# A change to a kernel

A Trainium2 kernel in raw Bass. Each change is traced through the code before it is run; then its result is given, and at the end why.

## The inputs

From the reference program:

~~~python
kernel_name = 'mk_dlrm_tower_d1_rec_r8_5b49fd'
~~~

The reference program's inputs, by name, type and shape:

~~~text
dense_ctx: float32 [512, 16]
ids: int32 [512, 32]
tbl_0: float32 [12500, 64]
tbl_1: float32 [125000, 64]
tbl_2: float32 [1000, 64]
tbl_3: float32 [12500, 64]
tbl_4: float32 [125000, 64]
tbl_5: float32 [1250, 64]
tbl_6: float32 [12500, 64]
tbl_7: float32 [1250, 64]
tbl_8: float32 [12500, 64]
tbl_9: float32 [125000, 64]
tbl_10: float32 [1250, 64]
tbl_11: float32 [1000, 64]
tbl_12: float32 [1000, 64]
tbl_13: float32 [1000, 64]
tbl_14: float32 [12500, 64]
tbl_15: float32 [1000, 64]
tbl_16: float32 [1250, 64]
tbl_17: float32 [1250, 64]
tbl_18: float32 [12500, 64]
tbl_19: float32 [1250, 64]
tbl_20: float32 [12500, 64]
tbl_21: float32 [1000, 64]
tbl_22: float32 [1250, 64]
tbl_23: float32 [1250, 64]
tbl_24: float32 [12500, 64]
tbl_25: float32 [1000, 64]
tbl_26: float32 [1000, 64]
tbl_27: float32 [1000, 64]
tbl_28: float32 [1250, 64]
tbl_29: float32 [1000, 64]
tbl_30: float32 [1000, 64]
tbl_31: float32 [1000, 64]
W_top1: float32 [272, 512]
b_top1: float32 [512]
W_top2: float32 [512, 256]
b_top2: float32 [256]
W_top3: float32 [256, 1]
L0_rec_W0: float32 [128, 1024]
L0_rec_b0: float32 [128]
L0_rec_W1: float32 [128, 2048]
L0_rec_b1: float32 [128]
L0_rec_W2: float32 [128, 2048]
L0_rec_b2: float32 [128]
~~~

## The kernel

This version passes the check below. Parts that the changes do not touch are left out, as marked.

~~~python
from contextlib import ExitStack
import concourse.bass as bass
from concourse import mybir
FP32 = mybir.dt.float32
INT32 = mybir.dt.int32
ALU = mybir.AluOpType
ACT = mybir.ActivationFunctionType
B, NF, K = 512, 32, 64
C = 64
P = 128
DENSE = 16
BANK = 512
GROUPS = B // P
TILES = 8
SMP = 2 * TILES
STEPS = B // SMP
IN_GROUP = P // SMP
QUARTERS = 4
FQ = NF // QUARTERS
PAIRS_OF_STEPS = STEPS // 2
LOOKUP_PAIRS = PAIRS_OF_STEPS - QUARTERS
PF = NF // 2
E8 = PF // 2
WIDE, TOP, LOW, CROSS = E8 * NF, E8 * PF, E8 * E8, E8 * PF
ONE, X_ALL = 0, 1
WIDE_A = X_ALL + NF
LOW_A = WIDE_A + WIDE
CR = LOW_A + LOW
TOP_B = CR + CROSS
LOW_B = TOP_B + TOP
X_A2 = LOW_B + LOW
COLS = X_A2 + PF
PAIRCOLS = X_A2 - WIDE_A
TW = PF + WIDE + LOW
A_FROM, B_FROM = X_ALL + PF, CR
BLOCKS = ((WIDE_A, 0, E8, 0, NF), (LOW_A, E8, E8, E8, E8), (CR, E8, E8, PF, PF),
          (TOP_B, PF, E8, PF, PF), (LOW_B, PF + E8, E8, PF + E8, E8))
NCH = PAIRCOLS // P
LOT = 4
LOTS = 2 * NCH
LOTS_AFTER = {0: 0, 1: 1, 3: 2, 4: 3, 6: 4}
H_AFTER = {2: (0,), 4: (1,), 5: (2,), 7: (3, 4)}
H1_ORDER = (2, 3, 0, 1)
SLOTS = 4
NS = 1 + NF
G1COLS, G0COLS = PF * SMP, NS * SMP // 4
KEEP = G1COLS + G0COLS
EARLY_GROUPS = GROUPS - 1
EARLY = EARLY_GROUPS * NF * C // KEEP
def dlrm_tower(nc, dense_ctx, ids, tables, W_top1, b_top1, W_top2, b_top2, W_top3,
               W0, b0, W1, b1, W2, b2, y_out):
    ctx = ExitStack()
    with ctx:
        def sb(name, shape, dt=FP32):
            return ctx.enter_context(nc.sbuf_tensor(name, shape, dt))
        def ps(name, shape):
            return ctx.enter_context(nc.psum_tensor(name, shape, FP32))
        def sem(name):
            return ctx.enter_context(nc.semaphore(name))
        XCOLS, PCOLS = GROUPS * NF * C, TILES * COLS
        xp = sb("xp", [P, XCOLS + 2 * PCOLS])
        X_rows = xp[:, 0:XCOLS].rearrange("p (u s) -> p u s", s=C)
        PX = [xp[:, XCOLS + e * PCOLS:XCOLS + (e + 1) * PCOLS].rearrange("p (t c) -> p t c", t=TILES)
              for e in range(2)]
        T_flat = sb("T_sb", [P, SMP * PF * NF])
        T_sb = T_flat[:, :].rearrange("p (h t z y) -> p h t z y", h=2, t=TILES, z=PF)
        PT = sb("PT", [P, SLOTS, BANK])
        E_q = sb("E_q", [P, FQ, K])
        H_sb = sb("H_sb", [P, BANK])
        H_T = sb("H_T", [P, TILES, C])
# ... lines 71 to 74 left out
        V_T = sb("V_T", [P, 4, P])
        b1_all = sb("b1_all", [P, C])
        W0T = sb("W0T", [P, NCH, C])
# ... lines 78 to 80 left out
        ident = sb("ident", [P, P])
# ... lines 82 to 97 left out
        W0_sym = T_flat[0:C, 7168:7168 + PAIRCOLS]
# ... lines 99 to 110 left out
        kept_out = nc.dram_tensor("kept_out", [STEPS, P, KEEP], FP32, kind="Internal").ap()
        psT = ps("psT", [P, 4, BANK])
        psP = ps("psP", [P, 2, BANK])
        psH = ps("psH", [P, BANK])
# ... lines 115 to 117 left out
        w0_in, w1_in, w2_in = sem("w0_in"), sem("w1_in"), sem("w2_in")
# ... lines 119 to 122 left out
        w0_sym = sem("w0_sym")
        zb_ready = sem("zb_ready")
        w_tr = sem("w_tr")
        w_evac = sem("w_evac")
        first_rows = [sem(f"first_rows{q}") for q in range(QUARTERS)]
        rows_in = sem("rows_in")
        lookups_begun = sem("lookups_begun")
        x_tr = sem("x_tr")
        x_evac = sem("x_evac")
        blocks_0 = sem("blocks_0")
        px_ready = sem("px_ready")
        px_used = sem("px_used")
        p_tr = sem("p_tr")
        lot_evac = [sem(f"lot_evac{k}") for k in range(2)]
        p_used = sem("p_used")
        h_evac = sem("h_evac")
        h_tr = sem("h_tr")
        ht_ready = sem("ht_ready")
        t_ready = sem("t_ready")
        a_evac = sem("a_evac")
        b_evac = sem("b_evac")
        mirrored = sem("mirrored")
        g1_kept = sem("g1_kept")
        g0_evac = sem("g0_evac")
        kept_sent = sem("kept_sent")
        kept_free = sem("kept_free")
        turns = sem("turns")
        g2_ready = sem("g2_ready")
        g2_evac = sem("g2_evac")
# ... lines 152 to 154 left out
        h1_ready, h1_evac = sem("h1_ready"), sem("h1_evac")
        h2_ready, h2_evac = sem("h2_ready"), sem("h2_evac")
        y_ready, y_evac, y_sent = sem("y_ready"), sem("y_evac"), sem("y_sent")
        W_BANKS = 4 + 4 + 4 + 3
        SMALL = 13
        block = ctx.enter_context(nc.Block())
        @block.sync
        def _(sp):
            sp.dma_start(ids_0[:, :], ids[0:P, :]).then_inc(ids0_in, 16)
            sp.dma_start(W1_raw.rearrange("p i z -> p (i z)"), W1).then_inc(w1_in, 16)
            sp.dma_start(W0_raw.rearrange("p i z -> p (i z)"), W0).then_inc(w0_in, 16)
            sp.dma_start(W2_raw.rearrange("p i z -> p (i z)"), W2).then_inc(w2_in, 16)
            sp.dma_start(d_raw, dense_ctx.rearrange("(g p) d -> p g d", p=P)).then_inc(w2_in, 16)
            sp.dma_start(b1_all[:, :], b1[0:C].unsqueeze(0).broadcast_to([P, C])).then_inc(b1_in, 16)
            for r in (slice(0, C), slice(C, P)):
                sp.dma_start(b0_col[r, :], b0[0:C].unsqueeze(1)).then_inc(small_in, 16)
                sp.dma_start(zb[r, 0:1], b0[C:P].unsqueeze(1)).then_inc(small_in, 16)
                sp.dma_start(zb[r, 1:2], b1[C:P].unsqueeze(1)).then_inc(small_in, 16)
            sp.dma_start(zb[:, 2:3], b2.unsqueeze(1)).then_inc(small_in, 16)
            sp.dma_start(Wt1[:, :, :], W_top1[0:2 * P, :].rearrange("(a p) n -> p a n", p=P)).then_inc(small_in, 16)
            sp.dma_start(Wt1d[:, :], W_top1[2 * P:2 * P + DENSE, :]).then_inc(small_in, 16)
            sp.dma_start(Wt2[:, :, :], W_top2.rearrange("(a p) n -> p a n", p=P)).then_inc(small_in, 16)
            sp.dma_start(Wt3[:, :], W_top3.rearrange("(a p) o -> p (a o)", p=P),
                         allow_slow_non_contiguous=True).then_inc(small_in, 16)
            sp.dma_start(bt1[:, :], b_top1.rearrange("(m p) -> p m", p=P),
                         allow_slow_non_contiguous=True).then_inc(small_in, 16)
            sp.dma_start(bt2[:, :], b_top2.rearrange("(m p) -> p m", p=P),
                         allow_slow_non_contiguous=True).then_inc(small_in, 16)
            sp.sem_inc(kept_free, 2)
            def send(n, e):
                sp.wait_ge(g1_kept, n + 1)
                sp.dma_start(kept_out[bass.ds(n, 1), :, :].rearrange("a p c -> (a p) c"), kept[:, e, :])\
                  .then_inc(kept_sent, 16)
                sp.wait_ge(kept_sent, 16 * (n + 1))
                sp.sem_inc(kept_free, 1)
            def fetch(n0, n1):
                sp.dma_start(G01[:, n0:n1, :], kept_out[n0:n1].rearrange("n p c -> p n c")).then_inc(g01_in, 16)
            early_pairs = EARLY_GROUPS * QUARTERS
            with sp.Fori(0, early_pairs) as r:
                for e in range(2):
                    send(2 * r + e, e)
            sp.wait_ge(px_ready, 2 * early_pairs)
            fetch(0, EARLY)
            with sp.Fori(early_pairs, PAIRS_OF_STEPS - 1) as r:
                for e in range(2):
                    send(2 * r + e, e)
            send(STEPS - 2, 0)
            sp.wait_ge(px_ready, STEPS)
            sp.wait_ge(px_used, STEPS - 1)
            fetch(EARLY, STEPS - 1)
            send(STEPS - 1, 1)
            fetch(STEPS - 1, STEPS)
            sp.wait_ge(y_evac, 1)
            sp.dma_start(y_out.rearrange("b o -> o b"), y_sb).then_inc(y_sent, 16)
            sp.wait_ge(y_sent, 16)
        @block.gpsimd
        def _(pool):
            nc.gpsimd.memset(ident[:, :], 0.0).then_inc(identity, 1)
            pool.wait_ge(identity, 1)
            nc.gpsimd.affine_select(out=ident[:, :], in_=ident[:, :], compare_op=ALU.not_equal, fill=1.0,
                                    base=0, pattern=[[-1, P]], channel_multiplier=1).then_inc(identity, 1)
            pool.wait_ge(ids0_in, 16)
            for z in range(NF):
                nc.gpsimd.indirect_dma_start(
                    out=E_0[:, z, :], out_offset=None, in_=tables[z],
                    in_offset=bass.IndirectOffsetOnAxis(ap=ids_0[:, z:z + 1], axis=0),
                ).then_inc(first_rows[z // FQ], 16)
            def lookups(g, q):
                pool.wait_ge(x_tr, QUARTERS * g + q)
                pool.sem_inc(lookups_begun, 1)
                if q == 0:
                    pool.dma_start(ids_g[:, :], ids[bass.ds(g * P, P), :]).then_inc(idsg_in, 16)
                    pool.wait_ge(idsg_in, 16 * g)
                    pool.sem_inc(lookups_begun, 1)
                for z in range(FQ * q, FQ * q + FQ):
                    nc.gpsimd.indirect_dma_start(
                        out=E_q[:, z - FQ * q, :], out_offset=None, in_=tables[z],
                        in_offset=bass.IndirectOffsetOnAxis(ap=ids_g[:, z:z + 1], axis=0),
                    ).then_inc(rows_in, 16)
            with pool.Fori(1, GROUPS) as g:
                for q in range(QUARTERS):
                    lookups(g, q)
        @block.tensor
        def _(pe):
            mm = nc.tensor.matmul
            def transposed_to(out, rows, first, eye):
                n = rows.shape[1]
                return mm(out[first:first + n], rows, eye, start=True, stop=True, tile_position=(0, first))
            def x_transposes(rows, bank):
                for a in range(FQ):
                    for h in range(2):
                        last = transposed_to(psP[:, bank, C * a:C * a + C], rows[:, a, :], C * h,
                                             ident[:, C * h:C * h + C])
                last.then_inc(x_tr, 1)
            def lot_transposes(m, e, c, lot):
                if c:
                    pe.wait_ge(lot_evac[lot], NCH * m + c)
                c0 = WIDE_A + P * c
                for a in range(LOT):
                    last = nc.tensor.transpose(psP[:, lot, P * a:P * a + P],
                                               PX[e][:, lot * LOT + a, c0:c0 + P], ident[:, :])
                last.then_inc(p_tr, 1)
            def h_matmuls(m, e, c):
                k = 2 * c
                for lot in range(2):
                    pe.wait_ge(lot_evac[lot], NCH * m + c + 1)
                for lot in range(2):
                    last = mm(psH[C * lot:C * lot + C, :], W0T[:, c, :],
                              PT[:, (LOTS * e + k + lot) % SLOTS, :],
                              start=(c == 0), stop=(c == NCH - 1), tile_position=(0, C * lot))
                last.then_inc(p_used, 1)
            def h_transposes(m):
                pe.wait_ge(h_evac, m + 1)
                for a in range(LOT):
                    last = nc.tensor.transpose(psT[:, 0, P * a:P * a + P], H_sb[:, P * a:P * a + P],
                                               ident[:, :])
                last.then_inc(h_tr, 1)
            count = [0]
            def next_bank():
                k = count[0]
                count[0] += 1
                if k >= 4:
                    pe.wait_ge(w_evac, k - 3)
                return psT[:, k % 4, :]
            pe.wait_ge(identity, 2)
            pe.wait_ge(w1_in, 16)
            def rows_to_xt(q):
                pe.wait_ge(first_rows[q], 16 * FQ)
                if q >= 2:
                    pe.wait_ge(x_evac, q - 1)
                x_transposes(E_0[:, FQ * q:FQ * q + FQ, :], q % 2)
# ... lines 286 to 296 left out
            for y in range(0, NF, 8):
                bank = next_bank()
                for a in range(8):
                    for j in range(4):
                        last = transposed_to(bank[:, C * a:C * a + C], W0_raw[:, :, y + a], NF * j, ident[:, C:P])
                last.then_inc(w_tr, 1)
            rows_to_xt(1)
            pe.wait_ge(w2_in, 32)
            for y in range(0, PF, 4):
                bank = next_bank()
                for a in range(4):
                    for part in range(2):
                        last = transposed_to(bank[:, P * a:P * a + P], W2_raw[:, 0:C, PF * part + y + a],
                                             C * part, ident[:, :])
                last.then_inc(w_tr, 1)
            bank = next_bank()
            for g in range(GROUPS):
                last = nc.tensor.transpose(bank[0:DENSE, P * g:P * g + P], d_raw[:, g, :], ident[:, :])
            last.then_inc(w_tr, 1)
            pe.wait_ge(w0_sym, 1)
            bank = next_bank()
            for c in range(NCH):
                last = nc.tensor.transpose(bank[:, C * c:C * c + C], W0_sym[:, P * c:P * c + P], ident[0:C, 0:C])
            last.then_inc(w_tr, 1)
            rows_to_xt(2)
            pe.wait_ge(v_raw, 1)
            bank = next_bank()
            for j in range(4):
                last = transposed_to(bank[:, 0:P], V_raw, NF * j, ident[:, :])
            last.then_inc(w_tr, 1)
            rows_to_xt(3)
            pe.wait_ge(w_evac, W_BANKS)
            for c in range(NCH):
                pe.wait_ge(blocks_0, (1, 1, 2, 3, 4)[c])
                for lot in range(2):
                    lot_transposes(0, 0, c, lot)
                if c:
                    h_matmuls(0, 0, c - 1)
            h_matmuls(0, 0, NCH - 1)
            h_transposes(0)
            pe.wait_ge(px_ready, 1)
            pe.wait_ge(small_in, 16 * SMALL)
            pe.sem_inc(g2_ready, 1)
            def step(n, e, lookups, last_step):
                m, f = n + 1, 1 - e
                if lookups:
                    pe.wait_ge(rows_in, 8 * FQ * (n + 2))
                    pe.wait_ge(lot_evac[1], NCH * (n + 1))
                    x_transposes(E_q, 1)
                pe.wait_ge(ht_ready, 2 * (n + 1))
                pe.wait_ge(g0_evac, n + 1)
                for t in range(TILES):
                    if t >= 2:
                        pe.wait_ge(a_evac, TILES * n + t - 1)
                        pe.wait_ge(b_evac, TILES * n + t - 1)
                    if t != 1:
                        pe.sem_inc(turns, 1)
# ... lines 354 to 364 left out
                    if t in LOTS_AFTER:
                        if t == 0:
                            pe.wait_ge(px_ready, m + 1)
                            if lookups:
                                pe.wait_ge(x_evac, QUARTERS + n // 2 + 1)
                        for lot in range(2):
                            lot_transposes(m, f, LOTS_AFTER[t], lot)
                def g0():
                    pe.wait_ge(g2_evac, n + 1)
                    pe.wait_ge(a_evac, TILES * (n + 1))
                    pe.wait_ge(b_evac, TILES * (n + 1))
                    g2(1)
                    for t in range(TILES):
                        for h in range(2):
                            x = PX[e][C * h:C * h + C, t, ONE:ONE + NS]
                            j, q = t % 4, t // 4
                            last = mm(psT[NF * j:NF * j + NF, 2 + h, NS * q:NS * q + NS], x[:, 1:], x,
                                      start=True, stop=True, tile_position=(C * h, NF * j))
                    last.then_inc(px_used, 1)
                done = [0]
                def g2(count):
                    for z in range(done[0], min(PF, done[0] + count)):
                        if z == E8:
                            pe.wait_ge(mirrored, 2 * (n + 1))
                            pe.sem_inc(turns, 1)
                        for part in range(2):
                            last = mm(psG[C * part:C * part + C, 0:SMP * PF], W1c[:, z, :],
                                      T_sb[:, :, :, z, PF * part:PF * part + PF].rearrange("p h t y -> p (h t) y"),
                                      start=(z == 0), stop=(z == PF - 1), tile_position=(0, C * part))
                        done[0] = z + 1
                        if z == PF - 1:
                            last.then_inc(g2_ready, 1)
                g0()
                if not last_step:
                    g2(2)
                    h_transposes(m)
                g2(PF)
            def pair(r, lookups, last_pair=False):
                step(2 * r, 0, lookups, False)
                step(2 * r + 1, 1, False, last_pair)
            with pe.Fori(0, LOOKUP_PAIRS) as r:
                pair(r, True)
            with pe.Fori(LOOKUP_PAIRS, PAIRS_OF_STEPS - 1) as r:
                pair(r, False)
# ... lines 409 to 430 left out
            last.then_inc(z0_ready, 1)
            def h1_parts(m, first):
                cols = slice(P * m, P * m + P)
                if first:
                    mm(psT[:, m, :], Wt1[:, 1, cols], zB, start=True, stop=False)
                    mm(psT[:, m, :], Wt1d[:, cols], dT[:, :], start=False, stop=False)
                else:
                    mm(psT[:, m, :], Wt1[:, 0, cols], zA, start=False, stop=True).then_inc(h1_ready, 1)
            pe.wait_ge(zb_evac, 1)
            for m in (2, 3):
# ... lines 441 to 458 left out
        def _(act):
            copy = nc.scalar.copy
            k = 0
            def weights():
                act.wait_ge(w_tr, k + 1)
                return psT[:, k % 4, :]
            for z in range(0, PF, 4):
                bank = weights().rearrange("p (a o) -> p a o", a=4)
                copy(W1c[:, z:z + 4, :], bank[:, :, 0:C])
                copy(W1h[:, z:z + 4, :], bank[:, :, C:P]).then_inc(w_evac, 1)
                k += 1
            act.wait_ge(zeroed, 1)
            for y in range(0, NF, 8):
                bank = weights().rearrange("p (a o) -> p a o", a=8)
                for j in range(4):
                    r = slice(NF * j, NF * j + NF)
                    last = copy(W0z[r, y:y + 8, j % 2, :], bank[r])
                last.then_inc(w_evac, 1)
                k += 1
            for y in range(0, PF, 4):
                copy(W2c[:, y:y + 4, :], weights().rearrange("p (a o) -> p a o", a=4)).then_inc(w_evac, 1)
                k += 1
            bank = weights()
            for g in range(GROUPS):
                cols = slice(P * g, P * g + P)
                last = copy(dT[:, cols].rearrange("d (n h t) -> d h n t", h=2, t=TILES),
                            bank[0:DENSE, cols].rearrange("d (h n t) -> d h n t", h=2, t=TILES))
            last.then_inc(w_evac, 1)
            k += 1
            copy(W0T[:, :, :], weights()[:, 0:C * NCH].rearrange("p (c i) -> p c i", i=C)).then_inc(w_evac, 1)
            k += 1
            bank = weights()
            for j in range(4):
                r = slice(NF * j, NF * j + NF)
                last = copy(V_T[r, j, :], bank[r, 0:P])
            last.then_inc(w_evac, 1)
            act.wait_ge(small_in, 16 * SMALL)
            def lot_copy(m, e, c, lot):
                act.wait_ge(p_tr, LOTS * m + 2 * c + lot + 1)
                if not (isinstance(m, int) and m == 0 and c < 2):
                    act.wait_ge(p_used, NCH * m + c - 1)
                copy(PT[:, (LOTS * e + 2 * c + lot) % SLOTS, :], psP[:, lot, :]).then_inc(lot_evac[lot], 1)
            def h_copies(m):
                act.wait_ge(p_used, NCH * (m + 1))
                nc.scalar.activation(H_sb[:, :], psH[:, :], ACT.Identity, bias=b0_col[:, :])\
                    .then_inc(h_evac, 1)
                act.wait_ge(h_tr, m + 1)
                for lot in range(2):
                    copy(H_T[:, LOT * lot:LOT * lot + LOT, :],
                         psT[:, 0, :].rearrange("p (a l i) -> p a l i", l=2, i=C)[:, :, lot, :])\
                        .then_inc(ht_ready, 1)
            for c in range(NCH):
                for lot in range(2):
                    lot_copy(0, 0, c, lot)
            h_copies(0)
            act.sem_inc(g2_evac, 1)
            def step(n, e, last_step):
                act.wait_ge(g2_ready, n + 1)
                act.wait_ge(kept_free, n + 1)
                G1 = kept[:, e, 0:G1COLS].rearrange("p (z h t) -> p h t z", z=PF, h=2)
                own, other = slice(C, P), slice(0, C)
                for t in range(TILES):
                    act.wait_ge(t_ready, TILES * n + t + 1)
                    pair = psT[own, 2 * (t % 2):2 * (t % 2) + 2, :]
                    cross = pair[:, :, 0:CROSS].rearrange("p h (z y) -> p h z y", z=E8)
                    low0 = CROSS + TOP
                    copy(T_sb[other, :, t, E8:PF, PF:NF], cross)
                    copy(T_sb[own, :, t, :, E8:PF], cross.rearrange("p h z y -> p h y z"))
                    copy(T_sb[own, :, t, 0:E8, PF:NF],
                         pair[:, :, CROSS:low0].rearrange("p h (z y) -> p h z y", z=E8))
                    copy(T_sb[own, :, t, E8:PF, PF + E8:NF],
                         pair[:, :, low0:low0 + LOW].rearrange("p h (z y) -> p h z y", z=E8))
                    copy(G1[own, :, t, :], pair[:, :, TW - PF:TW]).then_inc(b_evac, 1)
                    if not last_step and t in LOTS_AFTER:
                        lot_copy(n + 1, 1 - e, LOTS_AFTER[t], 1)
                if not last_step:
                    h_copies(n + 1)
                act.wait_ge(g2_ready, n + 2)
                copy(G2_sb[:, :, bass.ds(n * SMP, SMP)],
                     psG[:, 0:SMP * PF].rearrange("p (s y) -> p y s", y=PF)).then_inc(g2_evac, 1)
            with act.Fori(0, PAIRS_OF_STEPS - 1) as r:
                for e in range(2):
                    step(2 * r + e, e, False)
            step(STEPS - 2, 0, False)
            step(STEPS - 1, 1, True)
            act.wait_ge(zb_ready, 1)
            ident_plus = ACT.Identity
            act.wait_ge(z2_ready, 1)
            nc.scalar.activation(zB, psH[:, :], ident_plus, bias=zb64[:, 2:3]).then_inc(zb_evac, 1)
            act.wait_ge(z1_ready, 1)
            for half in range(2):
                r = slice(C * half, C * half + C)
                cols = slice(B // 2 * half, B // 2 * half + B // 2)
                nc.scalar.activation(zA[C:P, cols], psP[r, 0, 0:B // 2], ident_plus,
                                     bias=zb64[r, 1:2]).then_inc(za_evac, 1)
            act.wait_ge(z0_ready, 1)
            for j in range(4):
                r = slice(C * (j % 2), C * (j % 2) + C)
                nc.scalar.activation(zA[0:C, j:B:4], psT[r, j // 2, 0:P], ident_plus,
                                     bias=zb64[r, 0:1]).then_inc(za_evac, 1)
            for k, m in enumerate(H1_ORDER):
                act.wait_ge(h1_ready, k + 1)
                nc.scalar.activation(h1[:, m, :], psT[:, m, :], ACT.Relu, bias=bt1[:, m:m + 1])\
                    .then_inc(h1_evac, 1)
            act.wait_ge(h2_ready, 1)
            for m in range(2):
                nc.scalar.activation(h2[:, m, :], psP[:, m, :], ACT.Relu, bias=bt2[:, m:m + 1])\
                    .then_inc(h2_evac, 1)
            act.wait_ge(y_ready, 1)
            for g in range(GROUPS):
                cols = slice(P * g, P * g + P)
                last = copy(y_sb[:, cols].rearrange("o (h n t) -> o h n t", h=2, t=TILES),
                            psH[0:1, cols].rearrange("o (n h t) -> o h n t", h=2, t=TILES))
            last.then_inc(y_evac, 1)
        @block.vector
        def _(dve):
            tt = nc.vector.tensor_tensor
            cp = nc.vector.tensor_copy
            nc.vector.memset(V_T[:, :, :], 0.0)
            nc.vector.memset(W0z[:, :, :, :], 0.0).then_inc(zeroed, 1)
            dve.wait_ge(w0_in, 16)
            w0 = W0_raw[0:C, :, :]
            def weights_of(col, z, nz, y, ny, folded, width):
                out = W0_sym[:, col - WIDE_A:col - WIDE_A + nz * width].rearrange("p (z y) -> p z y", z=nz)
                out = out[:, :, width - ny:width] if folded else out[:, :, 0:ny]
                a = w0[:, z:z + nz, y:y + ny]
                if folded:
                    return tt(out, a, w0[:, y:y + ny, z:z + nz].rearrange("p y z -> p z y"), ALU.add)
                return cp(out, a)
            weights_of(WIDE_A, 0, E8, 0, E8, False, NF)
            weights_of(WIDE_A, 0, E8, E8, NF - E8, True, NF)
            weights_of(LOW_A, E8, E8, E8, E8, False, E8)
            weights_of(CR, E8, E8, PF, PF, True, PF)
            weights_of(TOP_B, PF, E8, PF, E8, False, PF)
            weights_of(TOP_B, PF, E8, PF + E8, E8, True, PF)
            weights_of(LOW_B, PF + E8, E8, PF + E8, E8, False, E8).then_inc(w0_sym, 1)
            dve.wait_ge(w2_in, 32)
            dve.wait_ge(b1_in, 16)
            tt(W2_b1, W2_raw, b1_all[:, :].unsqueeze(2).broadcast_to([P, C, NF]), ALU.mult).then_inc(v_products, 1)
            dve.wait_ge(v_products, 1)
            nc.vector.tensor_reduce(V_raw, W2_b1.rearrange("p i z -> p z i"), mybir.AxisListType.X, ALU.add)\
                .then_inc(v_raw, 1)
            dve.wait_ge(small_in, 16 * SMALL)
            nc.vector.tensor_scalar_mul(zb64[:, :], zb[:, :], float(K)).then_inc(zb_ready, 1)
            def x_copy(bank, out):
                cp(out, psP[:, bank, :].rearrange("p (a s) -> p a s", a=FQ)).then_inc(x_evac, 1)
            def xt(first_row, first_tile, z, n):
                return X_rows[:, bass.ds(first_row + z, n), bass.ds(first_tile, TILES)]\
                    .rearrange("p z t -> p t z")
            def outer(e, first_row, first_tile, block, y0, ny):
                col, z, nz, y, width = block
                return tt(PX[e][:, :, col:col + nz * width]
                          .rearrange("p t (z y) -> p t z y", z=nz)[:, :, :, y0 - y:y0 - y + ny],
                          xt(first_row, first_tile, z, nz).unsqueeze(3).broadcast_to([P, TILES, nz, ny]),
                          xt(first_row, first_tile, y0, ny).unsqueeze(2).broadcast_to([P, TILES, nz, ny]),
                          ALU.mult)
            def x_of(e, first_row, first_tile):
                cp(PX[e][:, :, X_ALL:X_ALL + NF], xt(first_row, first_tile, 0, NF))
                return cp(PX[e][:, :, X_A2:COLS], xt(first_row, first_tile, 0, PF))
            def products(e, first_row, first_tile):
                for block in BLOCKS:
                    outer(e, first_row, first_tile, block, block[3], block[4])
                x_of(e, first_row, first_tile).then_inc(px_ready, 1)
            for e in range(2):
                nc.vector.memset(PX[e][:, :, ONE:ONE + 1], 1.0)
            for q in range(QUARTERS):
                dve.wait_ge(x_tr, q + 1)
                x_copy(q % 2, X_rows[:, FQ * q:FQ * q + FQ, :])
                dve.wait_ge(x_evac, q + 1)
                for block in BLOCKS:
                    if block[3] <= FQ * q < block[3] + block[4]:
                        last = outer(0, 0, 0, block, FQ * q, FQ)
                        if q == QUARTERS - 1:
                            last.then_inc(blocks_0, 1)
            x_of(0, 0, 0).then_inc(px_ready, 1)
            dve.sem_inc(g0_evac, 1)
            products(1, 0, TILES)
            def lot_copy(m, e, c):
                dve.wait_ge(p_tr, LOTS * m + 2 * c + 1)
                dve.wait_ge(p_used, NCH * m + c - 1)
                cp(PT[:, (LOTS * e + 2 * c) % SLOTS, :], psP[:, 0, :]).then_inc(lot_evac[0], 1)
            def step(n, e, last_step):
                dve.wait_ge(g2_ready, n + 1)
                dve.wait_ge(kept_free, n + 1)
                G1 = kept[:, e, 0:G1COLS].rearrange("p (z h t) -> p h t z", z=PF, h=2)
                own, other = slice(0, C), slice(C, P)
                for t in range(TILES):
                    dve.wait_ge(t_ready, TILES * n + t + 1)
                    pair = psT[own, 2 * (t % 2):2 * (t % 2) + 2, :]
                    wide = pair[:, :, PF:PF + WIDE].rearrange("p h (z y) -> p h z y", z=E8)
                    cp(T_sb[own, :, t, 0:E8, :], wide)
                    cp(T_sb[other, :, t, :, 0:E8], wide[:, :, :, PF:NF].rearrange("p h z y -> p h y z"))
                    cp(T_sb[own, :, t, E8:PF, E8:PF],
                       pair[:, :, PF + WIDE:TW].rearrange("p h (z y) -> p h z y", z=E8))
                    cp(G1[own, :, t, :], pair[:, :, 0:PF]).then_inc(a_evac, 1)
                    if not last_step and t in LOTS_AFTER:
                        lot_copy(n + 1, 1 - e, LOTS_AFTER[t])
                dve.wait_ge(a_evac, TILES * (n + 1))
                dve.wait_ge(b_evac, TILES * (n + 1))
                T = T_flat[:, :].rearrange("p (s z y) -> p s z y", s=SMP, z=PF)
                for part in range(2):
                    r = slice(C * part, C * part + C)
                    y0, y1, y2 = PF * part, PF * part + E8, PF * part + PF
                    cp(T[r, :, E8:PF, y0:y1], T[r, :, 0:E8, y1:y2].rearrange("p s z y -> p s y z"))\
                        .then_inc(mirrored, 1)
                dve.wait_ge(px_used, n + 1)
                cp(kept[:, e, G1COLS:KEEP].rearrange("p (y h q) -> p h q y", y=NS, h=2),
                   psT[:, 2:4, 0:2 * NS].rearrange("p h (q y) -> p h q y", y=NS)).then_inc(g0_evac, 1)
            def kept_done(n):
                dve.wait_ge(g0_evac, n + 2)
                dve.sem_inc(g1_kept, 1)
            def pair(r, lookups, more):
                first_row = dve.snap(((r + 1) // QUARTERS) * NF) if more else 0
                first_tile = dve.snap(((r + 1) % QUARTERS) * 2 * TILES) if more else 0
                for e in range(2):
                    if lookups and e == 0:
                        dve.wait_ge(x_tr, QUARTERS + r + 1)
                        x_copy(1, X_rows[:, bass.ds((r + QUARTERS) * FQ, FQ), :])
                    step(2 * r + e, e, e == 1 and not more)
                    if more:
                        if lookups and e == 0:
                            dve.wait_ge(x_evac, QUARTERS + r + 1)
                        products(e, first_row, first_tile + TILES * e)
                    kept_done(2 * r + e)
            with dve.Fori(0, LOOKUP_PAIRS) as r:
# ... lines 684 to 687 left out
_TABLES = [f"tbl_{f}" for f in range(NF)]
_INS = ["dense_ctx", "ids", *_TABLES, "W_top1", "b_top1", "W_top2", "b_top2", "W_top3",
        "L0_rec_W0", "L0_rec_b0", "L0_rec_W1", "L0_rec_b1", "L0_rec_W2", "L0_rec_b2"]
def kernel(**inputs):
# ... lines 692 to 697 left out
    for name in _INS:
        a = _np.ascontiguousarray(inputs[name])
        arrays[f"in_{name}"] = a
        aps[name] = nc.dram_tensor(f"in_{name}", a.shape, _mybir.dt.from_np(a.dtype), kind="ExternalInput").ap()
    y = nc.dram_tensor("y", [B, 1], _mybir.dt.float32, kind="ExternalOutput").ap()
# ... lines 703 to 709 left out
~~~

## The check

Each version is built for the chip and then run in the instruction-level simulator with its race detector on. The run must end, and the outputs must be finite and agree with the reference within bounds. A version can fail by a data race, a semaphore race, a deadlock, NaN or inf, wrong values, a read of memory that it has not written, or a refusal by the build. The simulator fills memory that was never written with NaN and refuses most reads of bytes that still belong to an earlier tile.

## Change 1, to the kernel above

~~~diff
--- before.py
+++ after.py
@@ -20,27 +20,32 @@
 PAIRS_OF_STEPS = STEPS // 2
 LOOKUP_PAIRS = PAIRS_OF_STEPS - QUARTERS
 PF = NF // 2
-E8 = PF // 2
-WIDE, TOP, LOW, CROSS = E8 * NF, E8 * PF, E8 * E8, E8 * PF
+E8, E4 = PF // 2, PF // 4
+A_BLOCKS = ((0, E4, 0, NF), (E4, E4, E4, NF - E4), (E8, E4, E8, E8), (E8 + E4, E4, E8 + E4, E4))
+CROSS_BLOCK = (E8, E8, PF, PF)
+B_BLOCKS = tuple((PF + E4 * k, E4, PF + E4 * k, PF - E4 * k) for k in range(4))
+BLOCKS = A_BLOCKS + (CROSS_BLOCK,) + B_BLOCKS
 ONE, X_ALL = 0, 1
-WIDE_A = X_ALL + NF
-LOW_A = WIDE_A + WIDE
-CR = LOW_A + LOW
-TOP_B = CR + CROSS
-LOW_B = TOP_B + TOP
-X_A2 = LOW_B + LOW
+PAIRS = X_ALL + NF
+def columns_of(blocks):
+    return sum(nz * ny for _, nz, _, ny in blocks)
+FIRST = {block: PAIRS + columns_of(BLOCKS[:k]) for k, block in enumerate(BLOCKS)}
+PAIRCOLS = columns_of(BLOCKS)
+X_A2 = PAIRS + PAIRCOLS
 COLS = X_A2 + PF
-PAIRCOLS = X_A2 - WIDE_A
-TW = PF + WIDE + LOW
-A_FROM, B_FROM = X_ALL + PF, CR
-BLOCKS = ((WIDE_A, 0, E8, 0, NF), (LOW_A, E8, E8, E8, E8), (CR, E8, E8, PF, PF),
-          (TOP_B, PF, E8, PF, PF), (LOW_B, PF + E8, E8, PF + E8, E8))
-NCH = PAIRCOLS // P
+TW = PF + columns_of(A_BLOCKS)
+A_FROM, B_FROM = X_ALL + PF, FIRST[CROSS_BLOCK]
+CHUNKS = [(P * c, min(P, PAIRCOLS - P * c)) for c in range(-(-PAIRCOLS // P))]
+NCH = len(CHUNKS)
+LACKS = ((E4, 0, E4), (E8, 0, E8), (E8 + E4, E8, E4))
 LOT = 4
 LOTS = 2 * NCH
 LOTS_AFTER = {0: 0, 1: 1, 3: 2, 4: 3, 6: 4}
 H_AFTER = {2: (0,), 4: (1,), 5: (2,), 7: (3, 4)}
+LOT_0_BY_DVE = (0, 2, 4)
 H1_ORDER = (2, 3, 0, 1)
+LAST_Y = [block for block in BLOCKS if block[2] + block[3] == NF]
+BLOCKS_0_FOR = [sum(FIRST[block] - PAIRS < first + size for block in LAST_Y) for first, size in CHUNKS]
 SLOTS = 4
 NS = 1 + NF
 G1COLS, G0COLS = PF * SMP, NS * SMP // 4
@@ -141,7 +146,7 @@
         t_ready = sem("t_ready")
         a_evac = sem("a_evac")
         b_evac = sem("b_evac")
-        mirrored = sem("mirrored")
+        filled_in = [sem(f"filled_in{k}") for k in range(3)]
         g1_kept = sem("g1_kept")
         g0_evac = sem("g0_evac")
         kept_sent = sem("kept_sent")
@@ -158,6 +163,14 @@
         W_BANKS = 4 + 4 + 4 + 3
         SMALL = 13
         block = ctx.enter_context(nc.Block())
+        def fill_in(copy, k):
+            z, y, count = LACKS[k]
+            T = T_flat[:, :].rearrange("p (s z y) -> p s z y", s=SMP, z=PF)
+            for part in range(2):
+                r, y0 = slice(C * part, C * part + C), PF * part
+                copy(T[r, :, z:z + count, y0 + y:y0 + y + count],
+                     T[r, :, y:y + count, y0 + z:y0 + z + count].rearrange("p s z y -> p s y z"))\
+                    .then_inc(filled_in[k], 1)
         @block.sync
         def _(sp):
             sp.dma_start(ids_0[:, :], ids[0:P, :]).then_inc(ids0_in, 16)
@@ -249,18 +262,23 @@
             def lot_transposes(m, e, c, lot):
                 if c:
                     pe.wait_ge(lot_evac[lot], NCH * m + c)
-                c0 = WIDE_A + P * c
+                    pe.sem_inc(turns, 1)
+                first, size = CHUNKS[c]
                 for a in range(LOT):
-                    last = nc.tensor.transpose(psP[:, lot, P * a:P * a + P],
-                                               PX[e][:, lot * LOT + a, c0:c0 + P], ident[:, :])
+                    last = nc.tensor.transpose(psP[0:size, lot, P * a:P * a + P],
+                                               PX[e][:, lot * LOT + a, PAIRS + first:PAIRS + first + size],
+                                               ident[:, :])
                 last.then_inc(p_tr, 1)
             def h_matmuls(m, e, c):
                 k = 2 * c
                 for lot in range(2):
                     pe.wait_ge(lot_evac[lot], NCH * m + c + 1)
+                if CHUNKS[c][1] < P:
+                    pe.sem_inc(turns, 1)
+                r = slice(0, CHUNKS[c][1])
                 for lot in range(2):
-                    last = mm(psH[C * lot:C * lot + C, :], W0T[:, c, :],
-                              PT[:, (LOTS * e + k + lot) % SLOTS, :],
+                    last = mm(psH[C * lot:C * lot + C, :], W0T[r, c, :],
+                              PT[r, (LOTS * e + k + lot) % SLOTS, :],
                               start=(c == 0), stop=(c == NCH - 1), tile_position=(0, C * lot))
                 last.then_inc(p_used, 1)
             def h_transposes(m):
@@ -315,8 +333,9 @@
             last.then_inc(w_tr, 1)
             pe.wait_ge(w0_sym, 1)
             bank = next_bank()
-            for c in range(NCH):
-                last = nc.tensor.transpose(bank[:, C * c:C * c + C], W0_sym[:, P * c:P * c + P], ident[0:C, 0:C])
+            for c, (first, size) in enumerate(CHUNKS):
+                last = nc.tensor.transpose(bank[0:size, C * c:C * c + C], W0_sym[:, first:first + size],
+                                           ident[0:C, 0:C])
             last.then_inc(w_tr, 1)
             rows_to_xt(2)
             pe.wait_ge(v_raw, 1)
@@ -327,7 +346,7 @@
             rows_to_xt(3)
             pe.wait_ge(w_evac, W_BANKS)
             for c in range(NCH):
-                pe.wait_ge(blocks_0, (1, 1, 2, 3, 4)[c])
+                pe.wait_ge(blocks_0, BLOCKS_0_FOR[c])
                 for lot in range(2):
                     lot_transposes(0, 0, c, lot)
                 if c:
@@ -384,9 +403,9 @@
                 done = [0]
                 def g2(count):
                     for z in range(done[0], min(PF, done[0] + count)):
-                        if z == E8:
-                            pe.wait_ge(mirrored, 2 * (n + 1))
-                            pe.sem_inc(turns, 1)
+                        for k, lack in enumerate(LACKS):
+                            if z == lack[0]:
+                                pe.wait_ge(filled_in[k], 2 * (n + 1))
                         for part in range(2):
                             last = mm(psG[C * part:C * part + C, 0:SMP * PF], W1c[:, z, :],
                                       T_sb[:, :, :, z, PF * part:PF * part + PF].rearrange("p h t y -> p (h t) y"),
@@ -485,7 +504,10 @@
                             bank[0:DENSE, cols].rearrange("d (h n t) -> d h n t", h=2, t=TILES))
             last.then_inc(w_evac, 1)
             k += 1
-            copy(W0T[:, :, :], weights()[:, 0:C * NCH].rearrange("p (c i) -> p c i", i=C)).then_inc(w_evac, 1)
+            bank = weights()
+            for c, (first, size) in enumerate(CHUNKS):
+                last = copy(W0T[0:size, c, :], bank[0:size, C * c:C * c + C])
+            last.then_inc(w_evac, 1)
             k += 1
             bank = weights()
             for j in range(4):
@@ -497,11 +519,13 @@
                 act.wait_ge(p_tr, LOTS * m + 2 * c + lot + 1)
                 if not (isinstance(m, int) and m == 0 and c < 2):
                     act.wait_ge(p_used, NCH * m + c - 1)
-                copy(PT[:, (LOTS * e + 2 * c + lot) % SLOTS, :], psP[:, lot, :]).then_inc(lot_evac[lot], 1)
-            def h_copies(m):
+                r = slice(0, CHUNKS[c][1])
+                copy(PT[r, (LOTS * e + 2 * c + lot) % SLOTS, :], psP[r, lot, :]).then_inc(lot_evac[lot], 1)
+            def h_copy(m):
                 act.wait_ge(p_used, NCH * (m + 1))
                 nc.scalar.activation(H_sb[:, :], psH[:, :], ACT.Identity, bias=b0_col[:, :])\
                     .then_inc(h_evac, 1)
+            def h_t_copies(m):
                 act.wait_ge(h_tr, m + 1)
                 for lot in range(2):
                     copy(H_T[:, LOT * lot:LOT * lot + LOT, :],
@@ -510,7 +534,8 @@
             for c in range(NCH):
                 for lot in range(2):
                     lot_copy(0, 0, c, lot)
-            h_copies(0)
+            h_copy(0)
+            h_t_copies(0)
             act.sem_inc(g2_evac, 1)
             def step(n, e, last_step):
                 act.wait_ge(g2_ready, n + 1)
@@ -520,19 +545,27 @@
                 for t in range(TILES):
                     act.wait_ge(t_ready, TILES * n + t + 1)
                     pair = psT[own, 2 * (t % 2):2 * (t % 2) + 2, :]
-                    cross = pair[:, :, 0:CROSS].rearrange("p h (z y) -> p h z y", z=E8)
-                    low0 = CROSS + TOP
-                    copy(T_sb[other, :, t, E8:PF, PF:NF], cross)
-                    copy(T_sb[own, :, t, :, E8:PF], cross.rearrange("p h z y -> p h y z"))
-                    copy(T_sb[own, :, t, 0:E8, PF:NF],
-                         pair[:, :, CROSS:low0].rearrange("p h (z y) -> p h z y", z=E8))
-                    copy(T_sb[own, :, t, E8:PF, PF + E8:NF],
-                         pair[:, :, low0:low0 + LOW].rearrange("p h (z y) -> p h z y", z=E8))
+                    for block in (CROSS_BLOCK,) + B_BLOCKS:
+                        z, nz, y, ny = block
+                        first = FIRST[block] - B_FROM
+                        here = pair[:, :, first:first + nz * ny].rearrange("p h (z y) -> p h z y", z=nz)
+                        if z < PF:
+                            copy(T_sb[other, :, t, z:z + nz, y:y + ny], here)
+                            copy(T_sb[own, :, t, :, z:z + nz], here.rearrange("p h z y -> p h y z"))
+                        else:
+                            copy(T_sb[own, :, t, z - PF:z - PF + nz, y:y + ny], here)
                     copy(G1[own, :, t, :], pair[:, :, TW - PF:TW]).then_inc(b_evac, 1)
                     if not last_step and t in LOTS_AFTER:
-                        lot_copy(n + 1, 1 - e, LOTS_AFTER[t], 1)
+                        c = LOTS_AFTER[t]
+                        for lot in range(c in LOT_0_BY_DVE, 2):
+                            lot_copy(n + 1, 1 - e, c, lot)
                 if not last_step:
-                    h_copies(n + 1)
+                    h_copy(n + 1)
+                act.wait_ge(a_evac, TILES * (n + 1))
+                act.wait_ge(b_evac, TILES * (n + 1))
+                fill_in(copy, 1)
+                if not last_step:
+                    h_t_copies(n + 1)
                 act.wait_ge(g2_ready, n + 2)
                 copy(G2_sb[:, :, bass.ds(n * SMP, SMP)],
                      psG[:, 0:SMP * PF].rearrange("p (s y) -> p y s", y=PF)).then_inc(g2_evac, 1)
@@ -578,20 +611,18 @@
             nc.vector.memset(W0z[:, :, :, :], 0.0).then_inc(zeroed, 1)
             dve.wait_ge(w0_in, 16)
             w0 = W0_raw[0:C, :, :]
-            def weights_of(col, z, nz, y, ny, folded, width):
-                out = W0_sym[:, col - WIDE_A:col - WIDE_A + nz * width].rearrange("p (z y) -> p z y", z=nz)
-                out = out[:, :, width - ny:width] if folded else out[:, :, 0:ny]
-                a = w0[:, z:z + nz, y:y + ny]
-                if folded:
-                    return tt(out, a, w0[:, y:y + ny, z:z + nz].rearrange("p y z -> p z y"), ALU.add)
-                return cp(out, a)
-            weights_of(WIDE_A, 0, E8, 0, E8, False, NF)
-            weights_of(WIDE_A, 0, E8, E8, NF - E8, True, NF)
-            weights_of(LOW_A, E8, E8, E8, E8, False, E8)
-            weights_of(CR, E8, E8, PF, PF, True, PF)
-            weights_of(TOP_B, PF, E8, PF, E8, False, PF)
-            weights_of(TOP_B, PF, E8, PF + E8, E8, True, PF)
-            weights_of(LOW_B, PF + E8, E8, PF + E8, E8, False, E8).then_inc(w0_sym, 1)
+            last_product = PAIRS
+            for block in BLOCKS:
+                z, nz, y, ny = block
+                first = FIRST[block] - PAIRS
+                out = W0_sym[:, first:first + nz * ny].rearrange("p (z y) -> p z y", z=nz)
+                both = nz if y == z else 0
+                if both:
+                    cp(out[:, :, 0:both], w0[:, z:z + nz, y:y + both])
+                if both < ny:
+                    tt(out[:, :, both:ny], w0[:, z:z + nz, y + both:y + ny],
+                       w0[:, y + both:y + ny, z:z + nz].rearrange("p y z -> p z y"), ALU.add)
+            dve.sem_inc(w0_sym, 1)
             dve.wait_ge(w2_in, 32)
             dve.wait_ge(b1_in, 16)
             tt(W2_b1, W2_raw, b1_all[:, :].unsqueeze(2).broadcast_to([P, C, NF]), ALU.mult).then_inc(v_products, 1)
@@ -606,8 +637,9 @@
                 return X_rows[:, bass.ds(first_row + z, n), bass.ds(first_tile, TILES)]\
                     .rearrange("p z t -> p t z")
             def outer(e, first_row, first_tile, block, y0, ny):
-                col, z, nz, y, width = block
-                return tt(PX[e][:, :, col:col + nz * width]
+                z, nz, y, width = block
+                first = FIRST[block]
+                return tt(PX[e][:, :, first:first + nz * width]
                           .rearrange("p t (z y) -> p t z y", z=nz)[:, :, :, y0 - y:y0 - y + ny],
                           xt(first_row, first_tile, z, nz).unsqueeze(3).broadcast_to([P, TILES, nz, ny]),
                           xt(first_row, first_tile, y0, ny).unsqueeze(2).broadcast_to([P, TILES, nz, ny]),
@@ -617,7 +649,7 @@
                 return cp(PX[e][:, :, X_A2:COLS], xt(first_row, first_tile, 0, PF))
             def products(e, first_row, first_tile):
                 for block in BLOCKS:
-                    outer(e, first_row, first_tile, block, block[3], block[4])
+                    outer(e, first_row, first_tile, block, block[2], block[3])
                 x_of(e, first_row, first_tile).then_inc(px_ready, 1)
             for e in range(2):
                 nc.vector.memset(PX[e][:, :, ONE:ONE + 1], 1.0)
@@ -626,8 +658,9 @@
                 x_copy(q % 2, X_rows[:, FQ * q:FQ * q + FQ, :])
                 dve.wait_ge(x_evac, q + 1)
                 for block in BLOCKS:
-                    if block[3] <= FQ * q < block[3] + block[4]:
-                        last = outer(0, 0, 0, block, FQ * q, FQ)
+                    y0, y1 = max(block[2], FQ * q), min(block[2] + block[3], FQ * q + FQ)
+                    if y0 < y1:
+                        last = outer(0, 0, 0, block, y0, y1 - y0)
                         if q == QUARTERS - 1:
                             last.then_inc(blocks_0, 1)
             x_of(0, 0, 0).then_inc(px_ready, 1)
@@ -636,7 +669,8 @@
             def lot_copy(m, e, c):
                 dve.wait_ge(p_tr, LOTS * m + 2 * c + 1)
                 dve.wait_ge(p_used, NCH * m + c - 1)
-                cp(PT[:, (LOTS * e + 2 * c) % SLOTS, :], psP[:, 0, :]).then_inc(lot_evac[0], 1)
+                r = slice(0, CHUNKS[c][1])
+                cp(PT[r, (LOTS * e + 2 * c) % SLOTS, :], psP[r, 0, :]).then_inc(lot_evac[0], 1)
             def step(n, e, last_step):
                 dve.wait_ge(g2_ready, n + 1)
                 dve.wait_ge(kept_free, n + 1)
@@ -645,22 +679,21 @@
                 for t in range(TILES):
                     dve.wait_ge(t_ready, TILES * n + t + 1)
                     pair = psT[own, 2 * (t % 2):2 * (t % 2) + 2, :]
-                    wide = pair[:, :, PF:PF + WIDE].rearrange("p h (z y) -> p h z y", z=E8)
-                    cp(T_sb[own, :, t, 0:E8, :], wide)
-                    cp(T_sb[other, :, t, :, 0:E8], wide[:, :, :, PF:NF].rearrange("p h z y -> p h y z"))
-                    cp(T_sb[own, :, t, E8:PF, E8:PF],
-                       pair[:, :, PF + WIDE:TW].rearrange("p h (z y) -> p h z y", z=E8))
+                    for block in A_BLOCKS:
+                        z, nz, y, ny = block
+                        first = FIRST[block] - A_FROM
+                        here = pair[:, :, first:first + nz * ny].rearrange("p h (z y) -> p h z y", z=nz)
+                        cp(T_sb[own, :, t, z:z + nz, y:y + ny], here)
+                        if y + ny > PF:
+                            cp(T_sb[other, :, t, :, z:z + nz],
+                               here[:, :, :, PF - y:ny].rearrange("p h z y -> p h y z"))
                     cp(G1[own, :, t, :], pair[:, :, 0:PF]).then_inc(a_evac, 1)
-                    if not last_step and t in LOTS_AFTER:
+                    if not last_step and LOTS_AFTER.get(t) in LOT_0_BY_DVE:
                         lot_copy(n + 1, 1 - e, LOTS_AFTER[t])
                 dve.wait_ge(a_evac, TILES * (n + 1))
                 dve.wait_ge(b_evac, TILES * (n + 1))
-                T = T_flat[:, :].rearrange("p (s z y) -> p s z y", s=SMP, z=PF)
-                for part in range(2):
-                    r = slice(C * part, C * part + C)
-                    y0, y1, y2 = PF * part, PF * part + E8, PF * part + PF
-                    cp(T[r, :, E8:PF, y0:y1], T[r, :, 0:E8, y1:y2].rearrange("p s z y -> p s y z"))\
-                        .then_inc(mirrored, 1)
+                fill_in(cp, 0)
+                fill_in(cp, 2)
                 dve.wait_ge(px_used, n + 1)
                 cp(kept[:, e, G1COLS:KEEP].rearrange("p (y h q) -> p h q y", y=NS, h=2),
                    psT[:, 2:4, 0:2 * NS].rearrange("p h (q y) -> p h q y", y=NS)).then_inc(g0_evac, 1)
~~~

### Trace

**1. Hunks in order.**
- Constants: nine blocks replace five; `FIRST`, `CHUNKS`, `LACKS`, `LOT_0_BY_DVE` and `BLOCKS_0_FOR` appear.
- `mirrored` becomes `filled_in[0..2]`; a helper `fill_in` copies inside `T_flat`.
- PE: `lot_transposes`, `h_matmuls` and the W0 transposes take a short chunk; `turns` increments are added; the `blocks_0` thresholds change; `g2` waits on `filled_in` and loses one `turns`.
- ACT: W0T copied chunk by chunk; `lot_copy` on rows `r`; `h_copies` split in two; cross and B evacuations by block; some lot 0 copies; `fill_in(copy, 1)`.
- DVE: W0_sym is built in a loop ending in `dve.sem_inc(w0_sym, 1)`; `outer`, `products`, first-group blocks, `lot_copy`, A evacuations and `fill_in` 0 and 2 change.

**2. Column sums.** A blocks: 4·32 + 4·28 + 4·8 + 4·4 = 128 + 112 + 32 + 16 = 288. Cross: 128. B: 64 + 48 + 32 + 16 = 160. `PAIRCOLS` = 576, against 640 before. `CHUNKS` are four of 128 and (512, 64), so `NCH` stays 5 and `LOTS` 10. `COLS` = 33 + 576 + 16 = 625. `A_FROM` = 17 and `TW` = 304 ends at 321 = `B_FROM`; 321 + 304 = 625. Both windows match, and each fits a 512-column bank. `W0_sym` ends at 7168 + 576 = 7744 of 8192. The matmuls that fill psT are left out (partly left out: step).

**3. Does T get every entry?** Half 0 gets z 0–3 with y 0–31, z 4–7 with y 4–31, z 8–11 with y 8–15, z 12–15 with y 12–15, and from ACT z 8–15 with y 16–31. It lacks z 4–7/y 0–3, z 8–15/y 0–7 and z 12–15/y 8–11. `LACKS` = (4,0,4), (8,0,8), (12,8,4) names exactly these, and the mirrored sources (0–3, 4–7), (0–7, 8–15), (8–11, 12–15) are evacuated entries. Half 1 gets columns 0–7 from the two wide A blocks (slices 16:32 and 12:28, sixteen each), columns 8–15 from the cross block, and the same triangle from B. Coverage is complete.

**4. Is `fill_in` ordered?** Both engines first wait `a_evac` and `b_evac` at `TILES * (n + 1)`, whose increments sit on the last copy of each tile. The three destinations are disjoint and none is a source of another. PE reads z = 4, 8, 12 after `filled_in[k]` ≥ 2(n+1); each semaphore has one engine and two increments a step. z 0–3 need no fill. The next overwrite of T waits `g2_ready`. Ordered.

**5. Could the ACT reordering deadlock?** ACT runs `h_copy(n+1)`, then waits for the evacuations, fills, then `h_t_copies`. PE in `g0` needs only the evacuations and `g2_evac` n+1; then `g2(2)` reaches z = 2, `h_transposes` needs `h_evac`, already given, and z = 8 needs the ACT fill, which precedes ACT's wait on `h_tr`. There is no cycle. In the last step the same waits hold without the H parts.

**6. Two engines increment `lot_evac[0]`: semaphore race?** For m = 1, DVE takes c = 0, 2, 4 and ACT c = 1, 3. ACT's c = 1 copy waits `p_tr` ≥ 10 + 2 + 1 = 13, which PE signals after waiting `lot_evac[0]` ≥ 6, met by DVE's c = 0. DVE's c = 2 waits `p_tr` ≥ 15, after `lot_evac[0]` ≥ 7. From m to m+1, `h_matmuls(…, 4)` waits 5(m+1) first. Each increment is chained behind the previous one, so no wait has a choice. PT slots repeat every two chunks, and `p_used` ≥ 5m + c − 1 covers chunk c − 2. With transposes at t = 0, 1, 3, 4, 6 and `H_AFTER` at 2, 4, 5, 7, each needed count arrives; c = 4 at t = 6 needs 5m + 3, supplied at t = 5. The exact PE order at each t is left out (partly left out: step).

**7. Short chunk.** Transposes write `psP[0:64]`, copies read `r` = 0:64, W0T rows 0:64 of c = 4 are written, and the matmul contracts those 64 rows. Nothing unwritten is read. K = 64 starts at partition 0, legal for the row tile.

**8. First-group thresholds.** Blocks ending at y = 32 start at offsets 0, 128, 288, 416, 480, 528, 560. `BLOCKS_0_FOR` = 1, 2, 3, 5, 7. At q = 3 exactly these seven give an increment, in that order, each on the product itself. Blocks (8,4,8,8) and (12,4,12,4) complete at q = 1, earlier on DVE's FIFO. The values agree.

**9. The W0_sym weights.** Each diagonal 4×4 is copied unfolded and the rest added with its transpose, matching the unordered products. The values are right.

**10. Who says W0_sym is written?** The removed line put the increment on the instruction: `weights_of(LOW_B, ...).then_inc(w0_sym, 1)`. The new loop issues `cp` and `tt` with no increment, then `dve.sem_inc(w0_sym, 1)`. Does that mean the last write has landed? The Trainium skill's PSUM page says a semaphore operation is executed by the sequencer, which waits only for earlier instructions to be dispatched, so an increment on a separate instruction is not a completion signal; the increment belongs on the producing instruction or a drain. Neither is here, and no DVE self-wait stands between the last `cp` (block (28,4,28,4), offsets 560–575) and the increment.

**11. Does another wait cover it?** PE runs `pe.wait_ge(w0_sym, 1)`, then transposes `W0_sym[:, first:first + size]`, the last reading 512–575. Earlier PE waits are `w2_in` and `w_evac`, neither raised by DVE after these writes. `v_raw`, a later DVE completion, is awaited only after these transposes. ACT's `zeroed` comes before the loop. So PE's read of SBUF columns 7168 onward has no completion edge from DVE's writes. Elsewhere the code's separate increments are initial credits or follow a wait on completion, as in `dve.wait_ge(g0_evac, n + 2)` before `dve.sem_inc(g1_kept, 1)`. This one has no such wait.

**12. The dropped `turns` in `g2`.** No printed line waits on `turns`; the `filled_in` waits still precede the matmuls on PE's in-order stream. No fault is shown.

**13. Weighing.** The layout, fills, lot sharing and counts close. The W0_sym handoff does not: PE's transposes are released by a dispatch-time increment. It is a missing ordering on every schedule, met in the set-up before any step runs, and the race detector should report the write on VectorE against the read on TensorE. Stale values would be a consequence, ranked after it. The remaining doubt is whether the simulator treats a standalone increment as ordered after completion.

Verdict before the run: it fails with a data race (chance of passing: 12 in 100).

### Result

The version failed with a data race.

~~~text
RaceCondition: Single-core race (core 0)
READ(T_sb) without proper synchronization with prior op WRITE(T_sb) which is DVE instruction #3, but this READ is only synchronized with DVE instructions through #2.
Prior Instruction I-2790 : DVE TensorCopy wait:S[w0_in]>=16 out=[dt.float32@T_sb_set+7168:[[8192, 64], [32, 4], [1, 4]]] in=[dt.float32@T_sb_set:[[8192, 64], [32, 4], [1, 4]]] 
Current Instruction I-668 :  PE Matmult wait:S[w_evac]>=10 out=[dt.float32@psT_set+512:[[2048, 128], [1, 64]]] in=[dt.float32@ident_set:[[128, 64], [1, 64]], dt.float32@T_sb_set+7168:[[8192, 64], [1, 128]]] start_tensor_calc=True stop_tensor_calc=True is_transpose=True tile_size=(64, 128) tile_position=(0, 0) 
~~~

## Trying a fix

Steps 10 and 11 found this. DVE instruction #3 is the first block's `cp` at column 7168, after the two memsets; the PE read there is chunk 0's transpose. The wait `w_evac` >= 10 is `next_bank`'s, and `zeroed` orders DVE only through #2.

~~~diff
--- before.py
+++ after.py
@@ -619,9 +619,9 @@
                 both = nz if y == z else 0
                 if both:
-                    cp(out[:, :, 0:both], w0[:, z:z + nz, y:y + both])
+                    last = cp(out[:, :, 0:both], w0[:, z:z + nz, y:y + both])
                 if both < ny:
-                    tt(out[:, :, both:ny], w0[:, z:z + nz, y + both:y + ny],
-                       w0[:, y + both:y + ny, z:z + nz].rearrange("p y z -> p z y"), ALU.add)
-            dve.sem_inc(w0_sym, 1)
+                    last = tt(out[:, :, both:ny], w0[:, z:z + nz, y + both:y + ny],
+                              w0[:, y + both:y + ny, z:z + nz].rearrange("p y z -> p z y"), ALU.add)
+            last.then_inc(w0_sym, 1)
             dve.wait_ge(w2_in, 32)
             dve.wait_ge(b1_in, 16)
~~~

The last write is the `cp` of block (28, 4, 28, 4), where `both` equals `ny`. Its completion increment covers the earlier VectorE writes, as the passing version's single increment on `LOW_B` did. The count stays one, so `pe.wait_ge(w0_sym, 1)` is still met. No space or order of work changes. The remaining risk is a fault hidden behind this early one, in the shared lot copies, the fills or the left-out PE lines; the trace's counts make that less likely. Chance of passing: 87 in 100.

The patched version passed the check.

The pass confirms that the completion increment on the last `cp` or `tt` gives PE the edge it lacked, and shows no second fault behind it; the patched version was not run on a chip. The patch cures the fault and gives up no part of the change. The single pass does not prove each hunk by itself. The unused `last_product = PAIRS` is harmless.

## Why change 1 failed

The deciding rule is on the Trainium skill's PSUM page: a semaphore operation that only the sequencer executes waits for earlier instructions to be dispatched, not completed, so the increment belongs on the producer or on a drain. Before the change, `weights_of(LOW_B, ...).then_inc(w0_sym, 1)` protected the reads, because VectorE is strict FIFO. By that page a chip could let PE read weights not yet written; not run on one.

The trace in hindsight. Step 10 decided it, and step 11 closed the other routes. Its list of PE's earlier waits is incomplete: `identity`, `w1_in` and `first_rows` are printed too, none of them raised by VectorE, and lines 286 to 296 are left out. The message bears its conclusion out. The trace pointed to the last `cp`, at offsets 560–575; the message names the first, at 7168, under the same missing edge.

The failing run settles the doubt in step 13: the detector does not count the standalone increment as completion of the writes.

Recounted: 288 + 128 + 160 = 576 columns; thresholds 1, 2, 3, 5, 7; `p_tr` 13 and 15 for m = 1. Steps 2 and 6 leaned in part on left-out lines of PE's step. The patched version keeps the layout, fills and lot sharing that the trace closed, and it passed.

To carry over. When straight-line writes become a loop, check that the increment is still tied to completion, most simply by sitting on the last producing instruction; a separate `sem_inc` after the loop, with neither a wait on that completion nor an explicit drain before it, does not tell another engine that the writes have landed.
